# A change to a kernel

A Trainium2 kernel in raw Bass. Each change is traced through the code before it is run; then its result is given, and at the end why.

## The inputs

From the reference program:

~~~python
kernel_name = 'mk_xattn_seq_d4_seqx_r8_2e4dce'
~~~

The reference program's inputs, by name, type and shape:

~~~text
x: float32 [4, 256, 256]
ctx_2048: float32 [4, 256, 256]
mask_BxS2_bf1: bool [4, 256]
L0_xattn_ln1_w: float32 [256]
L0_xattn_ln1_b: float32 [256]
L0_xattn_ln2_w: float32 [256]
L0_xattn_ln2_b: float32 [256]
L0_xattn_maa_x: float32 [256]
L0_xattn_maa_w1: float32 [256, 160]
L0_xattn_maa_w2: float32 [5, 32, 256]
L0_xattn_maa_stack: float32 [5, 256]
L0_xattn_time_decay: float32 [256]
L0_xattn_decay_w1: float32 [256, 64]
L0_xattn_decay_w2: float32 [64, 256]
L0_xattn_faaaa: float32 [32, 8]
L0_xattn_Wr: float32 [256, 256]
L0_xattn_Wk: float32 [256, 256]
L0_xattn_Wv: float32 [256, 256]
L0_xattn_Wg: float32 [256, 256]
L0_xattn_Wo: float32 [256, 256]
L0_xattn_gn_w: float32 [256]
L0_xattn_gn_b: float32 [256]
L0_xattn_ffn_maa_k: float32 [256]
L0_xattn_ffn_maa_r: float32 [256]
L0_xattn_ffn_Wk: float32 [256, 256]
L0_xattn_ffn_Wr: float32 [256, 256]
L0_xattn_ffn_Wv: float32 [256, 256]
L1_xattn_Wq: float32 [256, 256]
L1_xattn_Wk: float32 [256, 256]
L1_xattn_Wv: float32 [256, 256]
L1_xattn_Wo: float32 [256, 256]
L1_xattn_ln_gamma: float32 [256]
L1_xattn_ln_beta: float32 [256]
L1_xattn_gate: float32 [1]
L2_xattn_ln1_w: float32 [256]
L2_xattn_ln1_b: float32 [256]
L2_xattn_ln2_w: float32 [256]
L2_xattn_ln2_b: float32 [256]
L2_xattn_maa_x: float32 [256]
L2_xattn_maa_w1: float32 [256, 160]
L2_xattn_maa_w2: float32 [5, 32, 256]
L2_xattn_maa_stack: float32 [5, 256]
L2_xattn_time_decay: float32 [256]
L2_xattn_decay_w1: float32 [256, 64]
L2_xattn_decay_w2: float32 [64, 256]
L2_xattn_faaaa: float32 [32, 8]
L2_xattn_Wr: float32 [256, 256]
L2_xattn_Wk: float32 [256, 256]
L2_xattn_Wv: float32 [256, 256]
L2_xattn_Wg: float32 [256, 256]
L2_xattn_Wo: float32 [256, 256]
L2_xattn_gn_w: float32 [256]
L2_xattn_gn_b: float32 [256]
L2_xattn_ffn_maa_k: float32 [256]
L2_xattn_ffn_maa_r: float32 [256]
L2_xattn_ffn_Wk: float32 [256, 256]
L2_xattn_ffn_Wr: float32 [256, 256]
L2_xattn_ffn_Wv: float32 [256, 256]
L3_xattn_ln1_scale: float32 [256]
L3_xattn_ln1_offset: float32 [256]
L3_xattn_wq1: float32 [256, 2048]
L3_xattn_bq1: float32 [2048]
L3_xattn_wk1: float32 [256, 2048]
L3_xattn_bk1: float32 [2048]
L3_xattn_wv1: float32 [256, 2048]
L3_xattn_bv1: float32 [2048]
L3_xattn_wo1: float32 [2048, 256]
L3_xattn_bo1: float32 [256]
L3_xattn_bias_k1: float32 [1, 1, 16, 128]
L3_xattn_bias_v1: float32 [1, 1, 16, 128]
L3_xattn_ln2_scale: float32 [256]
L3_xattn_ln2_offset: float32 [256]
L3_xattn_wq2: float32 [256, 2048]
L3_xattn_bq2: float32 [2048]
L3_xattn_wk2: float32 [256, 2048]
L3_xattn_bk2: float32 [2048]
L3_xattn_wv2: float32 [256, 2048]
L3_xattn_bv2: float32 [2048]
L3_xattn_wo2: float32 [2048, 256]
L3_xattn_bo2: float32 [256]
L3_xattn_bias_k2: float32 [1, 1, 16, 128]
L3_xattn_bias_v2: float32 [1, 1, 16, 128]
L3_xattn_ln_mlp_scale: float32 [256]
L3_xattn_ln_mlp_offset: float32 [256]
L3_xattn_w_fc1: float32 [256, 1024]
L3_xattn_b_fc1: float32 [1024]
L3_xattn_w_fc2: float32 [1024, 256]
L3_xattn_b_fc2: float32 [256]
~~~

## The kernel

This version passes the check below. Parts that the changes do not touch are left out, as marked.

~~~python
from contextlib import ExitStack
import concourse.bass as bass
from concourse import mybir
F32 = mybir.dt.float32
F32R = mybir.dt.float32r
U8 = mybir.dt.uint8
ALU = mybir.AluOpType
ACT = mybir.ActivationFunctionType
AX_X = mybir.AxisListType.X
P = 128
B, T, E = 4, 256, 256
NTOK = B * T
C = E // P
TILES = NTOK // P
HALF = 512
# ... lines 16 to 18 left out
HPC = P // D1
H3, D3 = 16, 128
KEYS = T + 2
F3 = 1024
FT = F3 // P
# ... lines 24 to 27 left out
UCOL = 30
NV = UCOL + S
G1, B1, GATE, LN3, BFC1 = 0, 2, 4, 5, 17
BQ, BK, BIASK = (BFC1 + FT + 32 * i for i in range(3))
HMASK = BIASK + 32
NVA = HMASK + HPC
# ... lines 34 to 36 left out
def build_program(nc, x_in, ctx_in, mask_in, prev_in, s0_in, const_in, wrk_in, vec_in, veca_in,
                  w1l_in, w3_in, wv_in, rows_in, bv_in, biasv_in, fc1_in, fc2_in, out):
    with ExitStack() as stack:
        def sem(name):
            return stack.enter_context(nc.semaphore(name))
        def sb(name, shape, dt=F32, where=stack):
            return where.enter_context(nc.sbuf_tensor(name, shape, dt))
        X = sb("X", [P, TILES, E])
# ... lines 45 to 49 left out
        CONST = sb("CONST", [P, 3, P])
        IDENT, CENTER, MEAN8 = CONST[:, 0, :], CONST[:, 1, :], CONST[:, 2, :]
        EPSC = sb("EPSC", [P, 1])
        VEC = sb("VEC", [P, 2, NV])
        VECA = sb("VECA", [P, NVA])
# ... lines 55 to 61 left out
        W1L = sb("W1L", [P, 4, C, E])
# ... lines 63 to 87 left out
        with ExitStack() as scope:
            HF = sb("HF", [P, C, NTOK], F32, scope)
            Hh = sb("Hh", [P, C, NTOK], F32R, scope)
# ... lines 91 to 95 left out
            WOh = sb("WOh", [P, 2, E], F32R, scope)
            WOl = sb("WOl", [P, 2, E], F32R, scope)
# ... lines 98 to 115 left out
            NS3 = sb("NS3", [P, 2, 2], F32, scope)
            RS3 = sb("RS3", [P, 2, 2], F32, scope)
# ... lines 118 to 126 stand in the diff
        FC1 = W1L[:, :, :, :].rearrange("p w c e -> p (w c e)").rearrange("p (c f) -> p c f", c=C)
        FC2 = KV1[:, 0, :].rearrange("p (f e) -> p f e", f=FT)
# ... lines 129 to 152 left out
        banks = [stack.enter_context(nc.psum_tensor(f"bank{i}", [P, 512], F32)) for i in range(8)]
# ... lines 154 to 157 left out
        turned = sem("turned")
        x_sum = sem("x_sum")
# ... lines 160 to 174 left out
        xkr_ready, fk_ready, fk_pos, fk_sq, fr_ready, fr_th, fv_ready, fv_mul = (
# ... lines 176 to 184 left out
        ld_wo, ld_aux, ld_bo, ld_fc1, ld_fc2, ld_bfc2 = (
            sem(n) for n in ("ld_wo", "ld_aux", "ld_bo", "ld_fc1", "ld_fc2", "ld_bfc2"))
        hb_ready = sem("hb_ready")
        h_rows, h_hi, h_lo, wqk_hi, wqk_lo, wo_hi, wo_lo, wv_hi, wv_lo, key_hi, key_lo = (
            sem(n) for n in ("h_rows", "h_hi", "h_lo", "wqk_hi", "wqk_lo", "wo_hi", "wo_lo", "wv_hi", "wv_lo",
                             "key_hi", "key_lo"))
        qk_full, qk_hi, qk_lo, v_full, v_added, v_hi, v_lo, o_full, o_added = (
            sem(n) for n in ("qk_full", "qk_hi", "qk_lo", "v_full", "v_added", "v_hi", "v_lo", "o_full",
                             "o_added"))
        s3_ready, s3_max, s3_shift, p3_ready, p3_inv, p3_scaled, p3_bias, p3_turned, pt3_hi, pt3_lo = (
# ... lines 195 to 202 stand in the diff
        block = stack.enter_context(nc.Block())
        def lnw(li, col, c):
            return VEC[:, li, col + c:col + c + 1]
        def ln_moments(dve, n, src, pairs):
            tiles = [2 * pair + k for pair in pairs for k in range(2)]
            for m in tiles:
                nc.vector.bn_stats(STAT[:, m, :], src[:, m, :]).then_inc(ln_stats, 1)
            for m in tiles:
                dve.wait_ge(ln_stats, TILES * n + m + 1)
                nc.vector.bn_aggr(MV[:, m, :], STAT[:, m, :]).then_inc(ln_mv, 1)
        def ln_normalise(dve, n, src, pairs, dst=None):
            dst = XNT if dst is None else dst
            for pair in pairs:
                t = slice(2 * pair, 2 * pair + 2)
                dve.wait_ge(ln_root, 4 * n + pair + 1)
                nc.vector.reciprocal(VE[:, t], VL[:, t]).then_inc(ln_inv, 1)
            for pair in pairs:
                dve.wait_ge(ln_inv, 4 * n + pair + 1)
                for m in (2 * pair, 2 * pair + 1):
                    nc.vector.tensor_scalar(dst[:, m, :], src[:, m, :], MV[:, m, 0:1], VE[:, m:m + 1],
                                            ALU.subtract, ALU.mult).then_inc(ln_rows, 1)
# ... lines 224 to 226 left out
        def ln_pair(dve, n, pair, x_count):
            dve.wait_ge(x_sum, x_count)
            ln_dve(dve, n, X, [pair])
        def ln_act(act, n, pairs=(0, 1, 2, 3)):
            for pair in pairs:
                t = slice(2 * pair, 2 * pair + 2)
                act.wait_ge(ln_mv, TILES * n + 2 * pair + 2)
                nc.scalar.activation(VL[:, t], MV[:, t, 1], ACT.Sqrt, bias=EPSC[:, 0:1]).then_inc(ln_root, 1)
        def turn(pe, src, c, hf, where):
            for k in range(4):
# ... lines 237 to 257 stand in the diff
        def earlier(line):
            step = {"qk": 8, "v": 4, "o": 8}
            return [(k, n - step[k]) for k, n in line]
        def products(case, s):
            if case == "prologue":
                at, before, line = 0, [None] * 4, PROLOGUE
# ... lines 264 to 270 stand in the diff
                line, todo = flat(case), slots(case)[s]
                k = sum(len(y) for y in slots(case)[:s])
                return [(*x, PRODUCT_BANKS[(at + k + m) % 4], (before + line)[k + m]) for m, x in enumerate(todo)]
            return [(*x, PRODUCT_BANKS[(at + m) % 4], (before + line)[m]) for m, x in enumerate(todo)]
# ... lines 275 to 281 stand in the diff
                else:
                    eng.wait_ge(o_added, 8 * I + n + 1)
        def attention_pairs(eng, a, pair):
            pair(8 * a, "first")
            with eng.Fori(8 * a + 1, 8 * a + 7) as i:
# ... lines 287 to 291 left out
        def _(sp):
# ... lines 293 to 298 left out
            sp.dma_start(W1L[:, :, :, :], w1l_in).then_inc(ld_w1l, 16)
# ... lines 300 to 305 left out
                            sp.dma_start(dst[p0:p0 + 16, :, :], src[:, 4 * c + b, :]).then_inc(moved[name], 16)
            def rwkv_moves(li):
# ... lines 308 to 313 stand in the diff
                        p0 = 32 * b + 16 * c
                        sp.dma_start(ATT[:, 4 * c + b, :], AS[p0:p0 + 16, :, :]).then_inc(moved[f"a{b // 2}"], 16)
            rwkv_moves(0)
# ... lines 317 to 322 stand in the diff
                             ).then_inc(ld_wqk, 16)
            def load_wo(H):
                sp.dma_start(WO3[:, :], w3_in[bass.ds(H, 1), :, 2, :].rearrange("o p e -> p (o e)")).then_inc(ld_wo3, 16)
            def load_wv(I):
                sp.dma_start(WV3[:, :, :], wv_in[bass.ds(I, 1), :, :, :].rearrange("o p c e -> p (o c) e")
# ... lines 328 to 336 stand in the diff
                sp.wait_ge(wo_lo, 2 * I + 1)
                load_wo(2 * I + 1)
                sp.wait_ge(v_added, 4 * I + 4)
                load_bv(I + 1)
                sp.wait_ge(wv_lo, I + 2)
                load_wv(I + 2)
                sp.wait_ge(wqk_lo, 2 * I + 4)
                load_qk(2 * I + 4)
                sp.wait_ge(wo_lo, 2 * I + 2)
                load_wo(2 * I + 2)
            sp.wait_ge(x_sum, 20)
# ... lines 348 to 351 left out
            sp.wait_ge(wqk_lo, 1)
# ... lines 353 to 368 stand in the diff
            sp.wait_ge(wo_lo, 29)
# ... lines 370 to 372 left out
            sp.wait_ge(wo_lo, 30)
# ... lines 374 to 383 stand in the diff
        @block.tensor
        def _(pe):
            def proj(bank, w, col, rhs, hf, m=0, stride=E):
                for c in range(C):
                    last = nc.tensor.matmul(banks[bank][:, :], w[:, col + stride * c + P * m:col + stride * c + P * m + P],
# ... lines 389 to 404 left out
            def context_rows():
                pe.wait_ge(ln_rows, 2 * TILES)
                for c, hf in TURN_ORDER:
                    turn(pe, XNC, c, hf, LOW)
            def audio_keys(q):
# ... lines 410 to 412 left out
                proj(4 + q, W1L[:, 1, :, :].rearrange("p c e -> p (c e)"), 0, AT, q % 2, q // 2).then_inc(k1_proj, 1)
# ... lines 414 to 419 stand in the diff
                ln_turn(pe, lns[0], where)
# ... lines 421 to 423 left out
                for i, q in enumerate(QUARTERS):
# ... lines 425 to 454 left out
                for q in QUARTERS:
                    c, hf = q // 2, q % 2
                    nc.tensor.matmul(banks[4 + q][:, :], WRK[:, DW2 + P * c:DW2 + P * c + P],
                                     DT[:, hf * HALF:(hf + 1) * HALF], start=True, stop=True).then_inc(proj_ready, 1)
                project(1, WK)
                mix(3)
                project(2, WV)
# ... lines 462 to 467 stand in the diff
                        if q == 0:
                            pe.wait_ge(g_ready, 4)
                        audio_keys(q)
                for n, k in enumerate((0, 1, 2, 3, 4, 5, "bonus", 6, 7)):
# ... lines 472 to 474 left out
                    else:
# ... lines 476 to 481 stand in the diff
                    if k == 1:
# ... lines 483 to 490 left out
                if li == 0:
                    pe.wait_ge(coef_ready, 1)
# ... lines 493 to 502 stand in the diff
                    c, hf = q // 2, q % 2
# ... lines 504 to 587 left out
            rwkv(0, (0, 2), LOW)
            audio()
            rwkv(1, (3, 4), HIGH)
            def three(out_, lh, ll, rh, rl, first, last):
# ... lines 592 to 600 stand in the diff
                    for c in range(C):
                        cs, ts = slice(c * D3, (c + 1) * D3), slice(hf * HALF, (hf + 1) * HALF)
                        last = three(banks[bank][:, :], WQKh[:, pr, w, cs], WQKl[:, pr, w, cs], rh[:, c, ts],
                                     rl[:, c, ts], c == 0, c == C - 1)
                    last.then_inc(qk_full, 1)
                elif kind == "v":
                    pe.wait_ge(wv_lo, I + n // 4 + 1)
                    for k in range(2):
                        for c in range(C):
                            ts = slice((2 * (n % 4) + k) * P, (2 * (n % 4) + k + 1) * P)
                            last = three(banks[bank][:, k * 2 * D3:(k + 1) * 2 * D3], CTh[:, c, ts], CTl[:, c, ts],
                                         WVh[:, c, :], WVl[:, c, :], c == 0, c == C - 1)
                    last.then_inc(v_full, 1)
                else:
# ... lines 615 to 628 stand in the diff
                        pe.wait_ge(p3_ready, 2 * G - 1 + tt)
                    ts = slice((2 * b + tt) * P, (2 * b + tt + 1) * P)
                    three(banks[tt][:, 0:KEYS], Q3h[:, par, ts], Q3l[:, par, ts], K3h[:, par, b, :],
                          K3l[:, par, b, :], True, True).then_inc(s3_ready, 1)
            def turn3(I, s):
                G = 8 * I + s
                pe.wait_ge(p3_scaled, 2 * G + 2)
                if not (isinstance(G, int) and G < 1):
                    pe.wait_ge(pt3_lo, G)
# ... lines 638 to 642 left out
            def values3(I, s):
                G, b, ds_ = 8 * I + s, s % 4, slice((s // 4 % 2) * D3, (s // 4 % 2 + 1) * D3)
                pe.wait_ge(pt3_lo, G + 1)
                pe.wait_ge(v_lo, 4 * I + (b + 1 if s >= 0 else b - 3))
                if not (isinstance(G, int) and G < 1):
                    pe.wait_ge(c3_lo, G)
                for ss in range(2):
                    m = 2 * b + ss
                    last = three(banks[4][:, 0:T], V3h[:, m, ds_], V3l[:, m, ds_],
                                 PT3h[:, s % 2, ss, :], PT3l[:, s % 2, ss, :], ss == 0, ss == 1)
                last.then_inc(c3_ready, 1)
# ... lines 654 to 660 stand in the diff
                    if lagged(case, s, 1):
                        turn3(I, s - 1)
                    for x in proj_[1:]:
                        product(I, *x)
# ... lines 665 to 713 stand in the diff
                for f in range(FT):
# ... lines 715 to 732 left out
        def _(act):
# ... lines 734 to 737 left out
            def context_rows():
                for i, (c, hf) in enumerate(TURN_ORDER):
                    act.wait_ge(turned, 8 + i + 1)
                    nc.scalar.activation(AT[:, 4 * c + 2 * hf:4 * c + 2 * hf + 2, :],
                                         banks[2 * c + hf][:, :].rearrange("p (b t) -> p b t", b=2), ACT.Identity,
                                         scale=VECA[:, G1 + c:G1 + c + 1],
                                         bias=VECA[:, B1 + c:B1 + c + 1]).then_inc(at_ready, 1)
# ... lines 745 to 751 left out
            def shifted_rows(li, n_ln, n_turn, w, b, prev, where):
# ... lines 753 to 756 left out
                for i, (c, hf) in enumerate(TURN_ORDER):
                    if i == 2 and n_ln:
                        ln_act(act, n_ln, (3,))
                    act.wait_ge(turned, 4 * n_turn + i + 1)
                    nc.scalar.activation(XN[:, 4 * c + 2 * hf:4 * c + 2 * hf + 2, 1:T + 1],
                                         banks[where[2 * c + hf]][:, :].rearrange("p (b t) -> p b t", b=2),
                                         ACT.Identity, scale=lnw(li, w, c), bias=lnw(li, b, c)).then_inc(xn_ready, 1)
            def take(q, dst, func=ACT.Copy, sem_=None, **kw):
# ... lines 765 to 770 stand in the diff
                    context()
                    ln_act(act, 1)
                for i, q in enumerate(QUARTERS):
# ... lines 774 to 803 left out
                for k in range(S):
                    nc.scalar.activation(RK[:, k, :], RS[:, k, :], ACT.Copy,
                                         scale=VEC[:, li, UCOL + k:UCOL + k + 1]).then_inc(coef_ru, 1)
# ... lines 807 to 812 stand in the diff
                    if k == 3:
                        act.wait_ge(coef_sum, li + 1)
                        nc.scalar.copy(CF[:, :], banks[4][:, 0:T]).then_inc(coef_ready, 1)
                for q in range(2):
                    act.wait_ge(summed, 9 * (li + 1))
                    nc.scalar.copy(AS[:, 2 * q:2 * q + 2, :],
                                   banks[q][:, :].rearrange("p (b t) -> p b t", b=2)).then_inc(att_out, 1)
# ... lines 820 to 825 stand in the diff
                    take(q, SQ, ACT.Square).then_inc(squared, 1)
                for i, q in enumerate(QUARTERS):
                    c, hf = q // 2, q % 2
                    v = slice(4 * c + 2 * hf, 4 * c + 2 * hf + 2)
                    act.wait_ge(gvar, 4 * li + i + 1)
                    nc.scalar.activation(SD[:, v, :], banks[q][:, :].rearrange("p (b t) -> p b t", b=2), ACT.Ln,
                                         bias=EPSC[:, 0:1]).then_inc(glog, 1)
# ... lines 833 to 843 left out
                for pair in range(4):
                    act.wait_ge(fr_ready, 4 * li + pair + 1)
                    nc.scalar.activation(RR[:, 2 * pair:2 * pair + 2, :],
                                         banks[pair][:, :].rearrange("p (b t) -> p b t", b=2), ACT.Tanh,
                                         scale=0.5).then_inc(fr_th, 1)
# ... lines 849 to 899 left out
            def wv_high(I):
                act.wait_ge(ld_wv, 16 * (I + 1))
                nc.scalar.copy(WVh[:, :, :], WV3[:, :, :]).then_inc(wv_hi, 1)
            def key_bias(H, par):
                act.wait_ge(hb_ready, H + 1)
                nc.scalar.copy(K3h[:, par, :, T:KEYS],
                               HB[:, par, 2:3].unsqueeze(2).to_broadcast([P, B, 2])).then_inc(key_hi, 1)
            def take_high(I, kind, n, bank, before):
# ... lines 908 to 914 stand in the diff
                    else:
# ... lines 916 to 921 stand in the diff
                    nc.scalar.copy(V3h[:, m:m + 2, :], V3[:, n % 2, :, :]).then_inc(v_hi, 1)
            def turned_high(I, s):
                act.wait_ge(p3_turned, 8 * I + s + 1)
                nc.scalar.copy(PT3h[:, s % 2, :, :],
                               banks[2][:, :].rearrange("p (s t) -> p s t", s=2)).then_inc(pt3_hi, 1)
            def weights3(I, s):
# ... lines 928 to 932 left out
                for tt in range(2):
                    nc.scalar.activation(P3[:, s % 2, tt, 0:T + 1], banks[tt][:, 0:T + 1], ACT.Exp,
                                         scale=D3 ** -0.5, bias=NS3[:, s % 2, tt:tt + 1],
                                         accum_out=RS3[:, s % 2, tt:tt + 1]).then_inc(p3_ready, 1)
            def context_high(I, s):
                act.wait_ge(c3_ready, 8 * I + s + 1)
                nc.scalar.copy(C3h[:, (s // 4) % 2, (s % 4) * T:(s % 4 + 1) * T], banks[4][:, 0:T]).then_inc(c3_hi, 1)
# ... lines 940 to 946 stand in the diff
                    if lagged(case, s, 1):
# ... lines 948 to 953 stand in the diff
                        qk_high(2 * I + 2, 0)
# ... lines 955 to 961 left out
                        key_bias(2 * I + 2, 0)
# ... lines 963 to 1000 stand in the diff
                hf, f = n // FT, n % FT
                act.wait_ge(fc1_ready, n + 1)
                nc.scalar.activation(G3[:, f, hf * HALF:(hf + 1) * HALF], banks[4 + n % 4][:, :], ACT.Gelu,
                                     bias=VECA[:, BFC1 + f:BFC1 + f + 1]).then_inc(gelu_out, 1)
        @block.vector
        def _(dve):
# ... lines 1007 to 1138 left out
            def audio():
# ... lines 1140 to 1163 left out
                def body(i, c, c_next, last=False):
                    for j in range(8):
# ... lines 1166 to 1181 left out
                        if b and not (last and j > 4):
                            h, par, c_ = 2 * i + j // 4 + 1, (j // 4 + 1) % 2, c if j < 4 else c_next
# ... lines 1184 to 1204 left out
                for pair in range(4):
                    dve.wait_ge(out1_ready, pair + 1)
                    nc.vector.scalar_tensor_tensor(X[:, 2 * pair:2 * pair + 2, :],
                                                   banks[pair][:, :].rearrange("p (m d) -> p m d", m=2),
                                                   GT[:, 0:1], X[:, 2 * pair:2 * pair + 2, :], ALU.mult,
                                                   ALU.add).then_inc(x_sum, 1)
# ... lines 1211 to 1213 left out
            audio()
            rwkv(1, 4, 12, next_ln=5)
# ... lines 1216 to 1222 stand in the diff
                                                       HB[:, pr, 0:1],
                                                       Q3h[:, pr, v].bitcast(F32), ALU.add,
                                                       ALU.subtract).then_inc(qk_lo, 1)
                    else:
                        v = slice(2 * hf, 2 * hf + 2)
                        nc.vector.scalar_tensor_tensor(K3l[:, pr, v, 0:T],
                                                       banks[bank][:, :].rearrange("p (b t) -> p b t", b=2),
                                                       HB[:, pr, 1:2],
                                                       K3h[:, pr, v, 0:T].bitcast(F32), ALU.add,
                                                       ALU.subtract).then_inc(qk_lo, 1)
                elif kind == "v":
                    dve.wait_ge(v_full, 4 * I + n + 1)
                    dve.wait_ge(ld_bv, 16 * (I + n // 4 + 1))
                    if not (isinstance(I, int) and 4 * I + n < 2):
                        dve.wait_ge(v_lo, 4 * I + n - 1)
                    nc.vector.tensor_tensor(V3[:, n % 2, :, :],
                                            banks[bank][:, :].rearrange("p (m d) -> p m d", m=2),
                                            BV[:, :].unsqueeze(1).to_broadcast([P, 2, 2 * D3]),
                                            ALU.add).then_inc(v_added, 1)
                else:
                    v = slice(2 * (n % 4), 2 * (n % 4) + 2)
                    dve.wait_ge(o_full, 8 * I + n + 1)
                    nc.vector.tensor_tensor(X[:, v, :], banks[bank][:, :].rearrange("p (m d) -> p m d", m=2),
                                            X[:, v, :], ALU.add).then_inc(o_added, 1)
# ... lines 1247 to 1268 left out
            def context_low(I, s):
                pr, v = (s // 4) % 2, slice((s % 4) * T, (s % 4 + 1) * T)
# ... lines 1271 to 1276 left out
            def key_bias_low(H, par):
                dve.wait_ge(key_hi, H + 1)
                nc.vector.tensor_tensor(K3l[:, par, :, T:KEYS],
                                        HB[:, par, 2:3].unsqueeze(2).to_broadcast([P, B, 2]),
                                        K3h[:, par, :, T:KEYS].bitcast(F32), ALU.subtract).then_inc(key_lo, 1)
            for a in range(2):
# ... lines 1283 to 1289 stand in the diff
                        if lagged(case, s, 4):
                            n = s - 4
                            if s:
                                take_low(I, *[x for x in products(case, s - 1) if x[0] == "o"][0])
# ... lines 1294 to 1314 left out
                        if s == 4 and not final:
                            dve.wait_ge(qk_lo, 8 * I + 8)
                            dve.wait_ge(key_lo, 2 * I + 2)
                            head_biases(2 * I + 3, 1)
# ... lines 1319 to 1362 stand in the diff
            def rwkv(li):
                for n in range(5):
                    for i, q in enumerate(QUARTERS):
# ... lines 1366 to 1368 left out
                        nc.gpsimd.tensor_tensor(X5[n % 3][:, v, :], X5[n % 3][:, v, :], XN[:, v, 1:T + 1],
                                                ALU.add).then_inc(x5_ready, 1)
# ... lines 1371 to 1385 left out
            def audio():
# ... lines 1387 to 1389 left out
                def scale(i, j):
# ... lines 1391 to 1514 left out
~~~

## The check

Each version is built for the chip and then run in the instruction-level simulator with its race detector on. The run must end, and the outputs must be finite and agree with the reference within bounds. A version can fail by a data race, a semaphore race, a deadlock, NaN or inf, wrong values, a read of memory that it has not written, or a refusal by the build. The simulator fills memory that was never written with NaN and refuses most reads of bytes that still belong to an earlier tile.

## Change 1, to the kernel above

~~~diff
--- before.py
+++ after.py
@@ -118,9 +118,10 @@
             RI3 = sb("RI3", [P, 2, 2], F32, scope)
             PB = sb("PB", [P, TILES, 32], F32, scope)
             PBT = sb("PBT", [32, NTOK], F32, scope)
-            BVD = sb("BVD", [P, H3, 32], F32, scope)
-            WAUX = sb("WAUX", [32, E], F32, scope)
         WOALL = KV1[:, :, :].rearrange("p k (h e) -> p (k h) e", e=E)
+        AUX = W1L[:, :, :, :].rearrange("p w c e -> p (w c e)")
+        BVD = AUX[:, 0:H3 * 32].rearrange("p (h k) -> p h k", h=H3)
+        WAUX = [AUX[0:32, H3 * 32 + E * a:H3 * 32 + E * (a + 1)] for a in range(2)]
         with ExitStack() as scope:
             HM3 = sb("HM3", [P, C, NTOK], F32, scope)
             G3 = sb("G3", [P, FT, NTOK], F32, scope)
@@ -195,8 +196,8 @@
             sem(n) for n in ("s3_ready", "s3_max", "s3_shift", "p3_ready", "p3_inv", "p3_scaled", "p3_bias",
                              "p3_turned", "pt3_hi", "pt3_lo"))
         c3_ready, c3_hi, c3_lo = sem("c3_ready"), sem("c3_hi"), sem("c3_lo")
-        pb_clear, pb_one, aux_ready, waux_out, pb_turned, pbt_out, aux_rows = (
-            sem(n) for n in ("pb_clear", "pb_one", "aux_ready", "waux_out", "pb_turned", "pbt_out", "aux_rows"))
+        pb_clear, pb_one, aux_ready, waux_out, pb_turned, pbt_out = (
+            sem(n) for n in ("pb_clear", "pb_one", "aux_ready", "waux_out", "pb_turned", "pbt_out"))
         hm_ready, fc1_ready, gelu_out, fc2_ready = (
             sem(n) for n in ("hm_ready", "fc1_ready", "gelu_out", "fc2_ready"))
         stored = sem("stored")
@@ -237,21 +238,23 @@
                 last = nc.tensor.transpose(banks[where[2 * c + hf]][:, k * P:(k + 1) * P],
                                            src[:, 4 * hf + k, c * P:(c + 1) * P], IDENT)
             last.then_inc(turned, 1)
-        def ln_turn(pe, n, where):
-            for hf in range(2):
+        def ln_turn(pe, n, where, halves=(0, 1)):
+            for hf in halves:
                 pe.wait_ge(ln_rows, TILES * n + 4 * hf + 4)
                 for c in range(C):
                     turn(pe, XNT, c, hf, where)
-        LOW, HIGH, MIXED = (0, 1, 2, 3), (4, 5, 6, 7), (2, 3, 6, 7)
+        LOW, HIGH, SPARE = (0, 1, 2, 3), (4, 5, 6, 7), (0, 1, 2, 4)
         TURN_ORDER = [(c, hf) for hf in range(2) for c in range(C)]
         def g_par(j):
             return j % 2
         PRODUCT_BANKS = (3, 5, 6, 7)
         PROJ = [[("v", 1), ("qk", 4)], [("v", 2), ("qk", 5)], [("v", 3), ("qk", 6)], [("qk", 7)], [("qk", 8)],
                 [("qk", 9)], [("qk", 10)], [("v", 4), ("qk", 11)]]
-        PROLOGUE = [("qk", 0), ("qk", 1), ("v", 0), ("qk", 2), ("qk", 3)]
+        PROLOGUE = [("qk", 1), ("qk", 3), ("v", 0), ("qk", 0), ("qk", 2)]
+        PLACE = {1: 0, 3: 1, 0: 2, 2: 3}
         def slots(case):
             return [[x for x in PROJ[s] if case != "last" or s < 4]
+                    + ([("pb", s - 6)] if case == "last" and s >= 6 else [])
                     + ([("o", s - 3)] if case != "first" or s >= 3 else []) for s in range(8)]
         def flat(case):
             return [x for y in slots(case) for x in y]
@@ -264,7 +267,7 @@
                 todo = PROLOGUE
             elif case == "end":
                 at, before = len(PROLOGUE + flat("first") + flat("last")), flat("last")[-4:]
-                line = todo = [("o", 5), ("o", 6), ("o", 7)]
+                line = todo = [("pb", 2), ("o", 5), ("pb", 3), ("o", 6), ("o", 7)]
             else:
                 at = len(PROLOGUE) + (0 if case == "first" else len(flat("first")))
                 before = PROLOGUE[-4:] if case == "first" else earlier(flat("steady")[-4:])
@@ -275,7 +278,9 @@
         def wait_taken(eng, I, product):
             if product is not None:
                 kind, n = product
-                if kind == "qk":
+                if kind == "pb":
+                    eng.wait_ge(pbt_out, 4 * (I // 8) + n + 1)
+                elif kind == "qk":
                     eng.wait_ge(qk_lo, 8 * I + n + 1)
                 elif kind == "v":
                     eng.wait_ge(v_added, 4 * I + n + 1)
@@ -308,6 +313,10 @@
                 to_scan(WT, WS, "w", decay_e, 4 * li)
                 for n, (src, dst, name) in enumerate(((KT, KS, "k"), (VT, VS, "v"), (RT, RS, "r"))):
                     to_scan(src, dst, name, proj_out, 18 * li + 6 + 4 * n)
+                if li == 1:
+                    sp.wait_ge(aux_ready, 1)
+                    load_aux(1)
+                    load_output_bias(0)
                 sp.wait_ge(att_out, 4 * (li + 1))
                 for b in range(B):
                     for c in range(C):
@@ -317,6 +326,14 @@
             sp.wait_ge(x_sum, 8)
             sp.dma_start(MU8[:, :], mask_in.to_broadcast([P, B * T])).then_inc(ld_mask, 16)
             sp.dma_start(WRK[:, :], wrk_in[1]).then_inc(ld_wrk, 16)
+            def load_aux(a):
+                sp.dma_start(WOALL, w3_in[H3 * a:H3 * (a + 1), :, 2, :].rearrange("h p e -> p h e")).then_inc(ld_wo, 16)
+                sp.dma_start(BVD, biasv_in[a]).then_inc(ld_aux, 16)
+            def load_output_bias(a):
+                sp.wait_ge(waux_out, a + 1)
+                sp.dma_start(WAUX[a][H3:H3 + 1, :], rows_in[a:a + 1, :]).then_inc(ld_bo, 16)
+            sp.wait_ge(x_sum, 12)
+            load_aux(0)
             rwkv_moves(1)
             def load_qk(H):
                 sp.dma_start(WQK[:, :, :], w3_in[bass.ds(H, 1), :, 0:2, :].rearrange("o p w e -> p (o w) e")
@@ -328,9 +345,6 @@
                              ).then_inc(ld_wv, 16)
             def load_bv(I):
                 sp.dma_start(BV[:, :], bv_in[bass.ds(I, 1), :].to_broadcast([P, 2 * D3])).then_inc(ld_bv, 16)
-            def load_aux(a):
-                sp.dma_start(WOALL, w3_in[H3 * a:H3 * (a + 1), :, 2, :].rearrange("h p e -> p h e")).then_inc(ld_wo, 16)
-                sp.dma_start(BVD[:, :, :], biasv_in[a]).then_inc(ld_aux, 16)
             def pair_loads(I):
                 sp.wait_ge(wqk_lo, 2 * I + 3)
                 load_qk(2 * I + 3)
@@ -353,16 +367,12 @@
             load_qk(1)
             sp.wait_ge(wv_lo, 1)
             load_wv(1)
-            load_aux(0)
-            sp.dma_start(FC1, fc1_in).then_inc(ld_fc1, 16)
+            load_output_bias(1)
+            sp.dma_start(FC2, fc2_in).then_inc(ld_fc2, 16)
             sp.dma_start(BFC2[:, :], rows_in[2:3, :].to_broadcast([P, E])).then_inc(ld_bfc2, 16)
             sp.wait_ge(wqk_lo, 2)
             load_qk(2)
-            with sp.Fori(0, 8) as i:
-                pair_loads(i)
-            sp.wait_ge(x_sum, 24)
-            load_aux(1)
-            with sp.Fori(8, 14) as i:
+            with sp.Fori(0, 14) as i:
                 pair_loads(i)
             sp.wait_ge(wqk_lo, 31)
             load_qk(31)
@@ -374,10 +384,10 @@
             load_wo(30)
             sp.wait_ge(wo_lo, 31)
             load_wo(31)
-            sp.wait_ge(aux_ready, 2)
-            sp.dma_start(FC2, fc2_in).then_inc(ld_fc2, 16)
+            sp.wait_ge(o_full, 128)
+            sp.dma_start(FC1, fc1_in).then_inc(ld_fc1, 16)
             for pair in range(4):
-                sp.wait_ge(x_sum, 30 + pair)
+                sp.wait_ge(x_sum, 22 + pair)
                 sp.dma_start(out.rearrange("b (h p) d -> p (b h) d", p=P)[:, 2 * pair:2 * pair + 2, :],
                              X[:, 2 * pair:2 * pair + 2, :]).then_inc(stored, 16)
             sp.wait_ge(stored, 64)
@@ -414,6 +424,13 @@
             def audio_values(pair):
                 pe.wait_ge(k1_out, pair + 1)
                 rows(4 + pair, W1L[:, 2, :, :].rearrange("p c e -> p (c e)"), AT, pair).then_inc(v1_proj, 1)
+            def bias_products(a, bank):
+                pe.wait_ge(ld_wo, 16 * (a + 1))
+                pe.wait_ge(ld_aux, 16 * (a + 1))
+                for h in range(H3):
+                    last = nc.tensor.matmul(banks[bank][0:32, 0:E], BVD[:, h, :], WOALL[:, h, :], start=(h == 0),
+                                            stop=(h == H3 - 1))
+                last.then_inc(aux_ready, 1)
             def rwkv(li, lns, where):
                 if li == 0:
                     pe.wait_ge(ld_small, 80)
@@ -462,6 +479,8 @@
                 mix(4)
                 project(3, WR)
                 project(4, WG)
+                if li == 1:
+                    bias_products(0, 3)
                 if li == 0:
                     context_rows()
                     for q in range(4):
@@ -476,6 +495,8 @@
                         pe.wait_ge(read_out, 8 * li + k + 1)
                         src = MK[k % 2]
                     for q in range(4):
+                        if li == 1 and n == 0 and q == 3:
+                            pe.wait_ge(waux_out, 1)
                         last = nc.tensor.matmul(banks[q][:, :], IDENT, src[:, 2 * q:2 * q + 2, :],
                                                 start=(n == 0), stop=(n == 8), skip_group_check=True)
                     last.then_inc(summed, 1)
@@ -493,10 +514,14 @@
                     for pair in range(4):
                         audio_values(pair)
                     pe.wait_ge(v1_ready, 4)
+                if li == 1:
+                    bias_products(1, 7)
                 for q in QUARTERS:
                     c, hf = q // 2, q % 2
                     if c == 0:
                         pe.wait_ge(moved[f"a{hf}"], 64 * (li + 1))
+                    if q == 3 and li == 1:
+                        pe.wait_ge(waux_out, 2)
                     nc.tensor.matmul(banks[4 + q][:, :], CENTER, ATT[:, 4 * c + 2 * hf:4 * c + 2 * hf + 2, :],
                                      start=True, stop=True).then_inc(centered, 1)
                 for i, q in enumerate(QUARTERS):
@@ -592,9 +617,14 @@
                 nc.tensor.matmul(out_, lh, rh, start=first, stop=False)
                 nc.tensor.matmul(out_, lh, rl, start=False, stop=False)
                 return nc.tensor.matmul(out_, ll, rh, start=False, stop=last)
-            def product(I, kind, n, bank, before):
+            def product(I, kind, n, bank, before, prologue=False):
                 wait_taken(pe, I, before)
-                if kind == "qk":
+                if kind == "pb":
+                    pe.wait_ge(p3_bias, 8 * I + 5 + n)
+                    for k in range(2):
+                        last = nc.tensor.transpose(banks[bank][0:32, k * P:(k + 1) * P], PB[:, 2 * n + k, :], IDENT)
+                    last.then_inc(pb_turned, 1)
+                elif kind == "qk":
                     pr, hf, w = (n // 4) % 2, (n // 2) % 2, n % 2
                     pe.wait_ge(wqk_lo, 2 * I + n // 4 + 1)
                     rh, rl = ((Hh, Hl), (CTh, CTl))[w]
@@ -615,14 +645,23 @@
                     pr = (n // 4) % 2
                     pe.wait_ge(c3_lo, 8 * I + n + 1)
                     pe.wait_ge(wo_lo, 2 * I + n // 4 + 1)
+                    a = I // 8 if isinstance(I, int) else 0
+                    ends = isinstance(I, int) and I % 8 == 7 and n >= 4
+                    if ends:
+                        pe.wait_ge(pbt_out, 4 * a + n - 3)
+                        pe.wait_ge(ld_bo, 32)
                     for tt in range(2):
                         ts = slice((2 * (n % 4) + tt) * P, (2 * (n % 4) + tt + 1) * P)
                         last = three(banks[bank][:, tt * E:(tt + 1) * E], C3h[:, pr, ts], C3l[:, pr, ts],
-                                     WOh[:, pr, :], WOl[:, pr, :], True, True)
+                                     WOh[:, pr, :], WOl[:, pr, :], True, not ends)
+                        if ends:
+                            last = nc.tensor.matmul(banks[bank][:, tt * E:(tt + 1) * E], PBT[0:32, ts], WAUX[a],
+                                                    start=False, stop=True)
                     last.then_inc(o_full, 1)
             def scores3(I, s):
                 par, b, G = s // 4, s % 4, 8 * I + s
-                pe.wait_ge(qk_lo, 8 * I + 4 * par + 2 * (b // 2) + 2)
+                first = isinstance(I, int) and I % 8 == 0 and par == 0
+                pe.wait_ge(qk_lo, 8 * I + 4 * par + (b // 2 + 3 if first else 2 * (b // 2) + 2))
                 pe.wait_ge(key_lo, 2 * I + par + 1)
                 for tt in range(2):
                     if not (isinstance(G, int) and G < 1):
@@ -654,7 +693,7 @@
             def pair(I, case):
                 for s in range(8):
                     todo = products(case, s)
-                    proj_ = [x for x in todo if x[0] != "o"]
+                    proj_ = [x for x in todo if x[0] in ("qk", "v")]
                     scores3(I, s)
                     if proj_:
                         product(I, *proj_[0])
@@ -665,49 +704,33 @@
                     if lagged(case, s, 2):
                         values3(I, s - 2)
                     for x in todo:
-                        if x[0] == "o":
+                        if x[0] in ("pb", "o"):
                             product(I, *x)
-            def bias_products(a):
-                pe.wait_ge(p3_ready, 128 * (a + 1))
-                pe.wait_ge(ld_wo, 16 * (a + 1))
-                pe.wait_ge(ld_aux, 16 * (a + 1))
-                for h in range(H3):
-                    last = nc.tensor.matmul(banks[0][0:32, 0:E], BVD[:, h, :], WOALL[:, h, :], start=(h == 0),
-                                            stop=(h == H3 - 1))
-                last.then_inc(aux_ready, 1)
-            def bias_rows(a):
-                pe.wait_ge(p3_bias, 64 * (a + 1))
-                pe.wait_ge(pt3_lo, 64 * (a + 1))
-                for m in range(TILES):
-                    last = nc.tensor.transpose(banks[2 + m // 4][0:32, (m % 4) * P:(m % 4 + 1) * P], PB[:, m, :], IDENT)
-                    if m % 4 == 3:
-                        last.then_inc(pb_turned, 1)
-                pe.wait_ge(pbt_out, 2 * (a + 1))
-                pe.wait_ge(ld_bo, 16 * (a + 1))
-                pe.wait_ge(c3_lo, 64 * (a + 1))
-                for pair in range(4):
-                    for k in range(2):
-                        m = 2 * pair + k
-                        last = nc.tensor.matmul(banks[(0, 1, 4, 5)[pair]][:, k * E:(k + 1) * E],
-                                                PBT[0:32, m * P:(m + 1) * P], WAUX[0:32, :], start=True, stop=True)
-                    last.then_inc(aux_rows, 1)
             for a in range(2):
-                pe.wait_ge(fr_th, 8)
-                ln_turn(pe, 5 + a, MIXED if a else LOW)
-                pe.wait_ge(h_lo, 4 * (a + 1))
-                for x in products("prologue", 0):
+                first = products("prologue", 0)
+                ln_turn(pe, 5 + a, SPARE, [0])
+                if a:
+                    pe.wait_ge(o_added, 64)
+                else:
+                    pe.wait_ge(x_sum, 20)
+                for x in first[0:2]:
+                    product(8 * a, *x)
+                ln_turn(pe, 5 + a, SPARE, [1])
+                product(8 * a, *first[2])
+                for hf, x in enumerate(first[3:]):
+                    pe.wait_ge(h_lo, 4 * a + 2 * hf + 2)
                     product(8 * a, *x)
                 attention_pairs(pe, a, pair)
                 I, ends = 8 * a + 7, products("end", 0)
-                bias_products(a)
                 turn3(I, 7)
+                product(I, *ends[0])
                 values3(I, 6)
-                product(I, *ends[0])
-                values3(I, 7)
                 product(I, *ends[1])
                 product(I, *ends[2])
-                bias_rows(a)
-            ln_turn(pe, 7, MIXED)
+                values3(I, 7)
+                product(I, *ends[3])
+                product(I, *ends[4])
+            ln_turn(pe, 7, SPARE)
             pe.wait_ge(ld_fc1, 16)
             pe.wait_ge(hm_ready, 4)
             for hf in range(2):
@@ -765,6 +788,9 @@
                 c, hf = q // 2, q % 2
                 return nc.scalar.activation(dst[:, 4 * c + 2 * hf:4 * c + 2 * hf + 2, :],
                                             banks[4 + q][:, :].rearrange("p (b t) -> p b t", b=2), func, **kw)
+            def bias_rows(a, bank):
+                act.wait_ge(aux_ready, a + 1)
+                nc.scalar.copy(WAUX[a], banks[bank][0:32, 0:E]).then_inc(waux_out, 1)
             def rwkv(li, lns, turns, where):
                 shifted_rows(li, lns[0], turns[0], LN1W, LN1B, 1, where)
                 if li == 0:
@@ -807,6 +833,8 @@
                 if li == 0:
                     for q in range(4):
                         audio_keys(q)
+                else:
+                    bias_rows(0, 3)
                 for k in range(2, S):
                     act.wait_ge(read_out, 8 * li + k - 1)
                     first_state(k)
@@ -820,6 +848,8 @@
                 if li == 0:
                     for pair in range(4):
                         audio_values(pair)
+                else:
+                    bias_rows(1, 7)
                 nc.scalar.activation(VL[:, 0:1], EPSC[:, 0:1], ACT.Ln)
                 for i, q in enumerate(QUARTERS):
                     act.wait_ge(centered, 4 * li + i + 1)
@@ -908,7 +938,7 @@
                 if kind == "qk":
                     pr, hf = (n // 4) % 2, (n // 2) % 2
                     act.wait_ge(hb_ready, 2 * I + n // 4 + 1)
-                    act.wait_ge(qk_full, 8 * I + n + 1)
+                    act.wait_ge(qk_full, 8 * I + (PLACE[n] if n < 4 else n) + 1)
                     if n % 2 == 0:
                         nc.scalar.activation(Q3h[:, pr, hf * HALF:(hf + 1) * HALF], banks[bank][:, :], ACT.Identity,
                                              bias=HB[:, pr, 0:1]).then_inc(qk_hi, 1)
@@ -916,6 +946,9 @@
                         nc.scalar.activation(K3h[:, pr, 2 * hf:2 * hf + 2, 0:T],
                                              banks[bank][:, :].rearrange("p (b t) -> p b t", b=2), ACT.Identity,
                                              bias=HB[:, pr, 1:2]).then_inc(qk_hi, 1)
+                elif kind == "pb":
+                    act.wait_ge(pb_turned, 4 * (I // 8) + n + 1)
+                    nc.scalar.copy(PBT[0:32, n * T:(n + 1) * T], banks[bank][0:32, 0:T]).then_inc(pbt_out, 1)
                 elif kind == "v":
                     m = 2 * (n % 4)
                     act.wait_ge(v_added, 4 * I + n + 1)
@@ -940,7 +973,7 @@
             def pair(I, case):
                 final = isinstance(I, int) and I == 15
                 for s in range(8):
-                    todo = [x for x in products(case, s) if x[0] != "o"]
+                    todo = [x for x in products(case, s) if x[0] in ("qk", "v")]
                     weights3(I, s)
                     if todo:
                         take_high(I, *todo[0])
@@ -948,6 +981,9 @@
                         turned_high(I, s - 1)
                     for x in todo[1:]:
                         take_high(I, *x)
+                    for x in products(case, s):
+                        if x[0] == "pb":
+                            take_high(I, *x)
                     if lagged(case, s, 2):
                         context_high(I, s - 2)
                     if s == 0 and not final:
@@ -963,38 +999,51 @@
                     if s == 3 and not final:
                         wv_high(I + 1)
             for a in range(2):
-                ln_act(act, 5 + a)
+                if a == 0:
+                    ln_act(act, 5)
+                def h_row(i):
+                    c, hf = TURN_ORDER[i]
+                    act.wait_ge(turned, 28 + 4 * a + i + 1)
+                    v = slice(hf * HALF, (hf + 1) * HALF)
+                    nc.scalar.activation(HF[:, c, v], banks[SPARE[2 * c + hf]][:, :], ACT.Identity,
+                                         scale=VECA[:, LN3 + 4 * a + c:LN3 + 4 * a + c + 1],
+                                         bias=VECA[:, LN3 + 4 * a + 2 + c:LN3 + 4 * a + 3 + c]).then_inc(h_rows, 1)
+                def h_high(i):
+                    c, hf = TURN_ORDER[i]
+                    v = slice(hf * HALF, (hf + 1) * HALF)
+                    act.wait_ge(h_rows, 4 * a + i + 1)
+                    nc.scalar.copy(Hh[:, c, v], HF[:, c, v]).then_inc(h_hi, 1)
+                first = products("prologue", 0)
                 if a == 0:
                     qk_high(0, 0)
                     wv_high(0)
                     key_bias(0, 0)
+                h_row(0)
+                h_row(1)
+                h_high(0)
+                h_high(1)
+                take_high(8 * a, *first[0])
+                h_row(2)
+                h_row(3)
+                h_high(2)
+                h_high(3)
+                take_high(8 * a, *first[1])
+                for x in first[2:]:
+                    take_high(8 * a, *x)
                 if a == 0:
                     qk_high(1, 1)
-                for i, (c, hf) in enumerate(TURN_ORDER):
-                    act.wait_ge(turned, 28 + 4 * a + i + 1)
-                    v = slice(hf * HALF, (hf + 1) * HALF)
-                    nc.scalar.activation(HF[:, c, v], banks[(MIXED if a else LOW)[2 * c + hf]][:, :], ACT.Identity,
-                                         scale=VECA[:, LN3 + 4 * a + c:LN3 + 4 * a + c + 1],
-                                         bias=VECA[:, LN3 + 4 * a + 2 + c:LN3 + 4 * a + 3 + c]).then_inc(h_rows, 1)
-                    act.wait_ge(h_rows, 4 * a + i + 1)
-                    nc.scalar.copy(Hh[:, c, v], HF[:, c, v]).then_inc(h_hi, 1)
-                for x in products("prologue", 0):
-                    take_high(8 * a, *x)
                 attention_pairs(act, a, pair)
-                act.wait_ge(aux_ready, a + 1)
-                nc.scalar.copy(WAUX[0:32, :], banks[0][0:32, 0:E]).then_inc(waux_out, 1)
-                act.wait_ge(waux_out, a + 1)
-                act.dma_start(WAUX[16:17, :], rows_in[a:a + 1, :]).then_inc(ld_bo, 16)
-                turned_high(8 * a + 7, 7)
-                context_high(8 * a + 7, 6)
-                context_high(8 * a + 7, 7)
-                for k in range(2):
-                    act.wait_ge(pb_turned, 2 * a + k + 1)
-                    nc.scalar.copy(PBT[0:32, k * HALF:(k + 1) * HALF], banks[2 + k][0:32, :]).then_inc(pbt_out, 1)
-            ln_act(act, 7)
+                I, ends = 8 * a + 7, products("end", 0)
+                turned_high(I, 7)
+                take_high(I, *ends[0])
+                context_high(I, 6)
+                ln_act(act, 6 + a, [0])
+                take_high(I, *ends[2])
+                context_high(I, 7)
+                ln_act(act, 6 + a, [1, 2, 3])
             for i, (c, hf) in enumerate(TURN_ORDER):
                 act.wait_ge(turned, 36 + i + 1)
-                nc.scalar.activation(HM3[:, c, hf * HALF:(hf + 1) * HALF], banks[MIXED[2 * c + hf]][:, :], ACT.Identity,
+                nc.scalar.activation(HM3[:, c, hf * HALF:(hf + 1) * HALF], banks[SPARE[2 * c + hf]][:, :], ACT.Identity,
                                      scale=VECA[:, LN3 + 8 + c:LN3 + 9 + c],
                                      bias=VECA[:, LN3 + 10 + c:LN3 + 11 + c]).then_inc(hm_ready, 1)
             for n in range(2 * FT):
@@ -1216,7 +1265,7 @@
             def take_low(I, kind, n, bank, before):
                 if kind == "qk":
                     pr, hf = (n // 4) % 2, (n // 2) % 2
-                    dve.wait_ge(qk_hi, 8 * I + n + 1)
+                    dve.wait_ge(qk_hi, 8 * I + (PLACE[n] if n < 4 else n) + 1)
                     if n % 2 == 0:
                         v = slice(hf * HALF, (hf + 1) * HALF)
                         nc.vector.scalar_tensor_tensor(Q3l[:, pr, v], banks[bank][:, :],
@@ -1283,7 +1332,7 @@
                 def pair(I, case):
                     final = isinstance(I, int) and I == 15
                     for s in range(8):
-                        todo = [x for x in products(case, s) if x[0] != "o"]
+                        todo = [x for x in products(case, s) if x[0] in ("qk", "v")]
                         row_max(I, s)
                         if lagged(case, s, 1):
                             keep_bias(I, s - 1, a)
@@ -1319,44 +1368,56 @@
                         if s == 5 and not final:
                             dve.wait_ge(hb_ready, 2 * I + 3)
                             key_bias_low(2 * I + 2, 0)
-                dve.wait_ge(x_sum, 20 + 4 * a)
                 if a == 0:
                     head_biases(0, 0)
                     head_biases(1, 1)
                     key_bias_low(0, 0)
+                if a:
+                    dve.wait_ge(pb_turned, 4)
                 nc.vector.memset(PB[:, :, :], 0.0).then_inc(pb_clear, 1)
                 dve.wait_ge(pb_clear, a + 1)
                 nc.vector.memset(PB[:, :, 16:17], 1.0).then_inc(pb_one, 1)
-                for i, (c, hf) in enumerate(TURN_ORDER):
+                def h_low(i):
+                    c, hf = TURN_ORDER[i]
                     dve.wait_ge(h_hi, 4 * a + i + 1)
                     v = slice(hf * HALF, (hf + 1) * HALF)
                     nc.vector.tensor_tensor(Hl[:, c, v], HF[:, c, v], Hh[:, c, v].bitcast(F32),
                                             ALU.subtract).then_inc(h_lo, 1)
-                for x in products("prologue", 0):
+                first = products("prologue", 0)
+                h_low(0)
+                h_low(1)
+                take_low(8 * a, *first[0])
+                h_low(2)
+                h_low(3)
+                for x in first[1:]:
                     take_low(8 * a, *x)
                 dve.wait_ge(pb_one, a + 1)
                 attention_pairs(dve, a, pair)
                 I, ends = 8 * a + 7, products("end", 0)
+                def moments(k):
+                    dve.wait_ge(o_added, 8 * I + 5 + k)
+                    ln_moments(dve, 6 + a, X, [k])
                 keep_bias(I, 7, a)
-                take_low(I, *products("last", 7)[0])
+                take_low(I, *[x for x in products("last", 7) if x[0] == "o"][0])
                 turned_low(I, 7)
                 context_low(I, 6)
-                take_low(I, *ends[0])
+                moments(0)
+                ln_normalise(dve, 6 + a, X, [0])
+                take_low(I, *ends[1])
                 context_low(I, 7)
-                take_low(I, *ends[1])
-                take_low(I, *ends[2])
-                dve.wait_ge(o_added, 64 * (a + 1))
-                for pair in range(4):
-                    dve.wait_ge(aux_rows, 4 * a + pair + 1)
-                    nc.vector.tensor_tensor(X[:, 2 * pair:2 * pair + 2, :],
-                                            banks[(0, 1, 4, 5)[pair]][:, :].rearrange("p (m d) -> p m d", m=2),
-                                            X[:, 2 * pair:2 * pair + 2, :], ALU.add).then_inc(x_sum, 1)
-                    ln_pair(dve, 6 + a, pair, 20 + 4 * a + pair + 1)
+                moments(1)
+                take_low(I, *ends[3])
+                ln_normalise(dve, 6 + a, X, [1])
+                moments(2)
+                take_low(I, *ends[4])
+                ln_normalise(dve, 6 + a, X, [2])
+                moments(3)
+                ln_normalise(dve, 6 + a, X, [3])
             dve.wait_ge(ln_rows, 64)
             dve.wait_ge(ld_bfc2, 16)
             nc.vector.tensor_tensor(X[:, :, :], X[:, :, :], BFC2[:, :].unsqueeze(1).to_broadcast([P, TILES, E]),
                                     ALU.add).then_inc(x_sum, 1)
-            dve.wait_ge(x_sum, 29)
+            dve.wait_ge(x_sum, 21)
             add_rows(fc2_ready, 0, (0, 1, 2, 3))
         @block.gpsimd
         def _(pool):
~~~

### Trace

**Step 1. Hunks in order.**
- BVD and both WAUX become views of W1L. BVD is elements 0:512, WAUX[0] is 512:768 and WAUX[1] is 768:1024, out of 2048 per partition.
- `aux_rows` is dropped.
- `ln_turn` gains `halves`. SPARE is banks 0, 1, 2, 4.
- PROLOGUE is reordered, PLACE is added, and "pb" products enter slots 6 and 7 and "end". `wait_taken` gains pb.
- SP: `load_aux(0)` comes after x_sum 12, `load_aux(1)` after aux_ready 1. FC2 loads early, FC1 after o_full 128. Output waits become 22 to 25.
- PE: bias products go to banks 3 and 7 in rwkv(1). The PBT×WAUX term joins the last o products. `fr_th` 8 goes, and `scores3` gets a new count.
- ACT and DVE: prologue, PBT copies and closing layer norms are interleaved. PB is guarded by pb_turned 4.

**Step 2. Is W1L free at `load_aux(0)`?** The DVE adds each increment x_sum. `rwkv(1, 4, 12, ...)` starts at 12, and the last four before it wait on `out1_ready`, the audio output. Reads of W1L and of KV1 by the audio stage feed that output, so x_sum 12 follows them. WOALL needs 16·256 = 4096 elements of KV1; the same view existed before. `load_aux(1)` overwrites BVD and WOALL only after `sp.wait_ge(aux_ready, 1)`, incremented by the last of the 16 matmuls. WAUX[0] is outside 0:512, so it survives.

**Step 3. Row 16 and the shared counts.** `bias_rows` writes WAUX[a]; the row DMA waits `waux_out, a + 1`. PE waits `ld_bo, 32`, both DMAs in full, so a partial count cannot satisfy it. ld_wo and ld_aux wait 16, then 32, and the second DMA is issued only after the first was consumed.

**Step 4. FC1 and FC2.** FC2 overwrites half of KV1 after waux_out 2, hence after both bias products. FC1 overwrites all of W1L after o_full 128 = 16 pairs × 8, which includes every WAUX matmul. PE still waits `ld_fc1, 16`.

**Step 5. Banks 3 and 7 in rwkv(1).** Could the bias copy collide with `summed` in bank 3? Before q == 3 at n == 0, PE waits `waux_out, 1`. Before centering into bank 7 it waits `waux_out, 2`. Earlier occupants: bank 7 held projections taken through `take` on ACT, a strict FIFO; the last of them, the gate's, is also read by the DVE, whose read PE's wait for `g_ready` 8 covers. ACT's later `bias_rows(0, 3)` precedes PE's second product through waux_out 1. The body of `mix` is left out, so bank 3's previous reader rests on unseen lines.

**Step 6. Deadlock in rwkv(1)?** SP reaches `wait_ge(aux_ready, 1)` after issuing all scan moves. PE's bias product needs only `load_aux(0)`, issued before those moves. ACT makes waux_out before its k = 2 wait. Nothing in that chain needs att_out, so there is no cycle.

**Step 7. Removed `fr_th` 8.** For a = 0, `ln_turn(pe, 5, SPARE, [0])` writes banks 0 and 2 at ln_rows 44, needing pairs 0 and 1 only. Bank 2 holds the Tanh input of pair 2. Is it still being read? Those rows need ln_root from `ln_act(act, 5)`, placed on ACT after all four Tanh instructions. The Trainium skill's VectorE and PSUM pages describe ScalarE's queue as strict FIFO, so these root increments come behind the reads. Half 1 (banks 1, 4) and products (3, 5, 6, 7) follow x_sum 20.

**Step 8. Prologue counts.** The qk order is 1, 3, 0, 2, and PLACE gives 0, 1, 2, 3. ACT waits qk_full 1, 2, 3, 4 and DVE waits qk_hi 1, 2, 3, 4 in that order. Banks: qk1 3, qk3 5, v0 6, qk0 7, qk2 3. qk2's `before` is qk1, waiting qk_lo 8I+2, which covers it. In "first", v1 follows qk3 with wait 8I+4. The weak wait for qk0 (8I+1) comes later for v2 and is already covered by 8I+4.

`scores3` waits 8I+3 for b = 0, 1: K halves and Q half 0 are done. For b = 2, 3 it waits 8I+4. qk0 waits h_lo 4a+2 and qk2 waits 4a+4, matching `h_low` 0,1 then 2,3. The h_lo 4 wait also frees banks 0, 1, 2 and 4 for scores, turns and values.

**Step 9. Prologue cycle?** ACT: rows 0, 1, qk1, rows 2, 3, qk3, v0, qk0, qk2. PE: turn half 0, qk1, qk3, turn half 1, v0, qk0, qk2. DVE follows the same order. ACT `qk_high(1, 1)` now comes last; the prologue needs only wqk_lo 8·2a+1, so not that copy. Pool's order is left out; the old ACT order had wv_high(0) before it. CTh's writer is also left out.

**Step 10. pb products.** "last" has 17 items: index 13 pb0, 14 o3, 15 pb1, 16 o4. pb0 follows qk7, o3 follows o0, pb1 follows o1, o4 follows o2. "first" is 17 and "steady" 20, so "last" starts at 22 and "end" at 39. End: pb2 bank 7 after pb0, o5 bank 3 after o3, pb3 bank 5 after pb1, o6 bank 6 after o4, o7 bank 7 after pb2. p3_bias 8I+5+n is exactly slot 4+n's `keep_bias`. `earlier` never receives a pb.

**Step 11. Bias accumulation.** For I = 7 and 15, n = 4..7, the three products leave `stop` false and the K=32 matmul ends the group with start false. PBT columns n·256 match ts = 2(n%4)P. Each X tile pair gets the row once per a. The second tt's start clears bits of a finished group only.

**Step 12. End order.** PE: turn7, pb2, values6, o5, pb3, values7, o6, o7. ACT: turned7, pb2, context6, root 0, pb3, context7, roots 1 to 3. DVE: bias7, o4, turned7, context6, moments 0, normalise 0, o5, context7, moments 1, o6, normalise 1, and so on. Moments k waits o_added 8I+5+k, which is o(4+k). Root 0 needs only moments 0. ACT's context7 needs values7, which needs c3_lo from context6, already behind. No cycle appears.

**Step 13. Second round and tail.** For a = 1 PE waits o_added 64; o7 waited pbt_out 4, so bank 5 is free. PB's memset waits pb_turned 4. Turn banks: bank 2 by pt3_lo, bank 4 by c3_lo. The dropped DVE x_sum wait is covered by `ln_pair`'s wait for 20. x_sum: 20, bias 21, outputs 22 to 25, matching SP.

**Step 14. Weighing.** No fault was found. The riskiest access is the PE transpose into bank 2 without fr_th, closed by `ln_act(act, 5)` standing behind the Tanh reads on ACT. Remaining doubt lies in omitted lines: Pool's order, `mix`, and the CTh source. The forecast is a pass.

Verdict before the run: it passes the check (chance of passing: 82 in 100).

### Result

The version passed the check.

## Why change 1 passed

A near version failed with a semaphore race:

~~~text
SemaphoreRace: PE (I-2915) waits for semaphore $196 ld_bo >= 16, which can be met by SP (I-160) (incremented it to 16) and also by SP (I-180) (incremented it to 32): on hardware the wait may pass after either.
~~~

From that version to this one:

~~~diff
--- before.py
+++ after.py
@@ -197,6 +197,6 @@
                              "p3_turned", "pt3_hi", "pt3_lo"))
         c3_ready, c3_hi, c3_lo = sem("c3_ready"), sem("c3_hi"), sem("c3_lo")
-        pb_clear, pb_one, aux_ready, waux_out, pb_turned, pbt_out, aux_rows = (
-            sem(n) for n in ("pb_clear", "pb_one", "aux_ready", "waux_out", "pb_turned", "pbt_out", "aux_rows"))
+        pb_clear, pb_one, aux_ready, waux_out, pb_turned, pbt_out = (
+            sem(n) for n in ("pb_clear", "pb_one", "aux_ready", "waux_out", "pb_turned", "pbt_out"))
         hm_ready, fc1_ready, gelu_out, fc2_ready = (
             sem(n) for n in ("hm_ready", "fc1_ready", "gelu_out", "fc2_ready"))
@@ -650,5 +650,5 @@
                     if ends:
                         pe.wait_ge(pbt_out, 4 * a + n - 3)
-                        pe.wait_ge(ld_bo, 16 * (a + 1))
+                        pe.wait_ge(ld_bo, 32)
                     for tt in range(2):
                         ts = slice((2 * (n % 4) + tt) * P, (2 * (n % 4) + tt + 1) * P)
~~~

The easiest break is the row 16 load into `WAUX`. Both row DMAs raise `ld_bo`, and both are issued early: `load_output_bias(0)` inside `rwkv_moves(1)`, and `load_output_bias(1)` after `load_wv(1)`. Their only waits of their own are `waux_out` 1 and 2, both reached in `rwkv(1)`. Nothing holds the second until PE's wait in pair 7.

The near version waited `16 * (a + 1)`, so 16 for a = 0. Its message names exactly that: `ld_bo >= 16` can be met by SP (I-160), to 16, or SP (I-180), to 32. This version waits `ld_bo, 32` in both rounds. That value needs both full increments, so both rows have landed before either `WAUX[a]` is read.

The deciding rule is behind the message: a wait must not be one that an increment it did not count can meet, unless that increment is ordered after the wait or after the increments that the wait counted. The Trainium skill's DMA page gives the chip side: with two DMAs in flight on one semaphore, early engine completions of the later can fill the count of the earlier.

The old kernel's wait for 16 was safe. ACT issued its second row DMA after `waux_out` 2, which needed PE's second `bias_products`, later in PE's program than the first `ld_bo` wait.

The trace in hindsight. The forecast was right. Step 3 decided it: `ld_bo, 32` takes "both DMAs in full", which is what the near version lacked.

Step 7 gives as its source: "VectorE and PSUM pages describe ScalarE's queue as strict FIFO". The PSUM and TensorE pages say so. Its conclusion stands, since `ln_act(act, 5)` follows the Tanh instructions.

The recounted product indices (13 to 16), bank starts (22, 39), `PLACE` waits and x_sum 22 to 25 hold.

Steps 2, 5, 9 and 13 leaned partly on left-out lines: the readers of W1L and KV1, `mix`, Pool's order, the writer of `CTh`, and the use of `ln_pair`. The pass settles these for the simulator alone.

To carry over. When DMAs that share a semaphore are moved earlier, check whether the later one can be issued before the wait on the earlier one's count. If it can, and its increments are not ordered after the earlier one's either, that intermediate count proves nothing, while a wait for the full total of both does.
